# A change to a kernel

A Trainium2 kernel in Tile for eight cores. Each change is traced through the code before it is run; then its result is given, and at the end why.

## The inputs

From the reference program:

~~~python
kernel_name = 'mk_seq_preln_d2_jaxref_r8_9247a7'
~~~

The reference program's inputs, by name, type and shape, before any split over the cores:

~~~text
L0_attn_x: bfloat16 [16, 512, 128]
L0_attn_Wq: bfloat16 [128, 128]
L0_attn_bq: bfloat16 [128]
L0_attn_Wk: bfloat16 [128, 128]
L0_attn_bk: bfloat16 [128]
L0_attn_Wv: bfloat16 [128, 128]
L0_attn_bv: bfloat16 [128]
L0_attn_Wo: bfloat16 [128, 128]
L0_attn_bo: bfloat16 [128]
L0_ffn_rw1: bfloat16 [128, 512]
L0_ffn_rb1: bfloat16 [512]
L0_ffn_rw2: bfloat16 [512, 8]
L0_ffn_rb2: bfloat16 [8]
L0_ffn_W1: bfloat16 [8, 128, 512]
L0_ffn_b1: bfloat16 [8, 512]
L0_ffn_W2: bfloat16 [8, 512, 128]
L0_ffn_b2: bfloat16 [8, 128]
L1_attn_w_qkv: bfloat16 [128, 3072]
L1_attn_w_out: bfloat16 [1024, 128]
L1_attn_b_out: bfloat16 [128]
L1_attn_logit_scale: bfloat16 [16, 1, 1]
L1_ffn_phi_w: bfloat16 [2048, 128]
L1_ffn_phi_b: bfloat16 [2048]
L1_ffn_expert_w: bfloat16 [64, 128, 128]
L1_ffn_expert_b: bfloat16 [64, 128]
~~~

## The kernel

This version passes the check below. Parts that the changes do not touch are left out, as marked.

~~~python
import numpy as np
import ml_dtypes
from concourse import mybir
import concourse.bass as bass
from concourse.kernels.custom_comms.mesh import tile_mesh_allgather_device, tile_mesh_alltoall_device
BF = mybir.dt.bfloat16
F32 = mybir.dt.float32
HF = mybir.dt.float16
A = mybir.AluOpType
AF = mybir.ActivationFunctionType
AX = mybir.AxisListType
GROUPS = [list(range(8))]
LN2 = float(np.log(2.0))
LIM_A, LIM_L, LIM_S = 39.0, 75.0, 75.0
def input_shard_spec():
    c = ("core_a", "core_b", "hbm")
    return {
        "L0_attn_x": (c, None, None),
        "L1_ffn_expert_w": (c, None, None),
        "L1_ffn_expert_b": (c, None),
    }
def _consts():
    bf = ml_dtypes.bfloat16
    out = {}
    cols = []
    def put(name, a):
        a = np.asarray(a, np.float32)
        out[name] = (sum(x.shape[1] for x in cols), a.shape[1])
        cols.append(a)
    put("ident", np.eye(128))
    sel = np.zeros((128, 4, 4, 32))
# ... lines 32 to 45 left out
    rs = np.zeros((4, 2, 16, 2, 8, 2, 64))
# ... lines 47 to 53 left out
    pos = np.arange(512)
    tab = np.zeros((29, 2, 4, 512), np.float64)
    sel = np.zeros((29, 2, 4, 4, 32))
    for j in range(4):
        for a in range(7):
            sel[7 * j + a, :, :, j, 8 + a] = 1
        for g in range(4):
            for row, w, v in ((0, 1, pos - 63.5), (3, 0, -1.0 * pos)):
                r = slopes[4 * g + j] * np.sqrt(8.0) * v
                for s in range(3):
                    b = r.astype(bf).astype(np.float64)
                    r = r - b
                    tab[7 * j + row + s, w, g] = b
                    tab[7 * j + row + s, 1 - w, g] = 1
            tab[7 * j + 6, 1, g] = 1
    tab[28] = 1
    return out, c, tab.reshape(29, 4096).astype(bf), sel.reshape(29, 1024).astype(bf)
def kernel(tc, ins, outs):
    nc = tc.nc
    out = outs[0]
    idx, cnp, tabn, seln = _consts()
    cdram = nc.inline_tensor(cnp, name="kc_misc")
    tabd = nc.inline_tensor(tabn, name="kc_tab")
    seld = nc.inline_tensor(seln, name="kc_sel")
    V, S, G, T = nc.vector, nc.scalar, nc.gpsimd, nc.tensor
    mm = T.matmul
    with (
        tc.sbuf_pool(name="cst", bufs=1) as cp,
        tc.sbuf_pool(name="wrk", bufs=2) as wp,
        tc.psum_pool(name="ps", bufs=2) as pp,
    ):
        S.preload_act_table_set("natural_log_exp_and_others")
        def st_tile():
            return pp.tile([128, 2, 512], F32, name="st", tag="st", bufs=2)
        def mm_tile(dt=F32, shape=None):
            return pp.tile(shape or [128, 512], dt, name="mmt", tag="mm", bufs=2)
        def yb_tile(shape):
            return pp.tile(shape, F32, name="ybt", tag="yb", bufs=1)
        def acc_tile(dt=F32, shape=None):
            return pp.tile(shape or [128, 512], dt, name="acct", tag="acc", bufs=1)
        wz = cp.tile([128, 512], BF, name="wz")
        V.memset(wz[:], 0.0)
        def warm(n, tile_fn=mm_tile):
            ps = tile_fn(F32, [128, 512])
            with tc.high_priority(-1000000):
                for _ in range(n):
                    mm(ps[:], wz[:, 0:128], wz[:], start=True, stop=True)
        warm(44)
        x = [cp.tile([128, 4, 128], F32, name=f"x{b}") for b in range(2)]
        xin = cp.tile([128, 2, 4, 128], BF, name="xin")
        cst = cp.tile([128, cnp.shape[1]], BF, name="cst")
        wraw = cp.tile([128, 4, 128], BF, name="wraw")
        tab = wp.tile([29, 2, 4, 512], BF, name="tab", tag="e8", bufs=3)
        asel = wp.tile([29, 2, 4, 4, 32], BF, name="asel", tag="hx", bufs=4)
        def ldx(b):
            nc.sync.dma_start(out=xin[:, b], in_=ins["L0_attn_x"][b].rearrange("(p t) d -> p t d", t=4))
        def ldw(eng, i, n):
            eng.dma_start(out=wraw[:, i], in_=ins["L0_attn_" + n][:, :])
        nc1 = idx["rsel"][0]
        phr = wp.tile([128, 16, 128], BF, name="phr", tag="hx", bufs=4)
        ldx(0)
        S.dma_start(out=cst[:, 0:nc1], in_=cdram[:, 0:nc1])
        ldw(nc.sync, 0, "Wq")
        S.dma_start(out=asel[:].rearrange("p w g j d -> p (w g j d)"), in_=seld[:, :])
        ldw(nc.sync, 1, "Wk")
        S.dma_start(out=tab[:].rearrange("p w g f -> p (w g f)"), in_=tabd[:, :])
        ldx(1)
        ldw(nc.sync, 2, "Wv")
        for i, n in enumerate(("bq", "bk")):
            nc.sync.dma_start(out=asel[28:29, i, :, :, 0:8], in_=ins["L0_attn_" + n][:].rearrange("(o g j d) -> o g j d", o=1, g=4, d=8))
        nc.sync.dma_start(out=phr[:], in_=ins["L1_ffn_phi_w"][:, :].rearrange("(c p) d -> p c d", p=128))
        C = {k: cst[:, o:o + n] for k, (o, n) in idx.items()}
        ident = C["ident"]
        ident16 = cp.tile([128, 128], HF, name="ident16")
        V.tensor_copy(ident16[:], ident)
        brow = cp.tile([64, 128], BF, name="brow")
        G.memset(brow[:], 0.0)
        G.dma_start(out=brow[36:52], in_=ins["L1_ffn_phi_b"][:].rearrange("(a b) -> a b", b=128))
        G.dma_start(out=brow[54:55], in_=ins["L0_attn_bv"][:].rearrange("(a b) -> a b", b=128))
        rows = cp.tile([128, 3, 128], BF, name="rows")
        G.memset(rows[:], 0.0)
        ones = cp.tile([128, 128], BF, name="ones")
        G.memset(ones[:], 1.0)
        G.dma_start(out=rows[0:1, 0], in_=ins["L0_attn_bo"][:].rearrange("(a b) -> a b", a=1))
        G.dma_start(out=rows[0:1, 1], in_=ins["L1_attn_b_out"][:].rearrange("(a b) -> a b", a=1))
        G.dma_start(out=rows[0:1, 2, 0:8], in_=ins["L0_ffn_rb2"][:].rearrange("(a b) -> a b", a=1))
        b2r = cp.tile([16, 128], BF, name="b2r")
        G.memset(b2r[:], 0.0)
        G.dma_start(out=b2r[:].rearrange("(e s) d -> e s d", s=2)[:, 0], in_=ins["L0_ffn_b2"][:, :])
        lsb = cp.tile([128, 16], BF, name="lsb")
        G.dma_start(out=lsb[:], in_=ins["L1_attn_logit_scale"][:, :, :].rearrange("h a b -> (a b) h").to_broadcast([128, 16]))
        ebr = cp.tile([8, 128], BF, name="ebr")
        G.dma_start(out=ebr[:], in_=ins["L1_ffn_expert_b"][:, :])
        zd = nc.inline_tensor(np.zeros((1, 4096), ml_dtypes.bfloat16), name="kc_zero")
        W1r = wp.tile([128, 8, 512], BF, name="W1r", tag="e8", bufs=3)
        W1b = wp.tile([128, 8, 512], BF, name="W1b", tag="e8", bufs=3)
        rwr = wp.tile([128, 2, 512], BF, name="rwr", tag="pt", bufs=9)
# ... lines 151 to 159 left out
        rw2 = cp.tile([128, 4, 8], BF, name="rw2")
        nc.sync.dma_start(out=rw2[:], in_=ins["L0_ffn_rw2"][:, :].rearrange("(c p) e -> p c e", p=128))
        rw1 = cp.tile([128, 512], HF, name="rw1")
        W1 = cp.tile([128, 8, 512], HF, name="W1")
        W2 = cp.tile([128, 8, 4, 128], BF, name="W2")
        nc.sync.dma_start(out=W2[:], in_=ins["L0_ffn_W2"][:, :, :].rearrange("e (c p) d -> p e c d", p=128))
        wqkv = cp.tile([128, 3072], BF, name="wqkv")
        nc.sync.dma_start(out=wqkv[:], in_=ins["L1_attn_w_qkv"][:, :])
        wout = cp.tile([128, 8, 128], BF, name="wout")
        nc.sync.dma_start(out=wout[:], in_=ins["L1_attn_w_out"][:, :].rearrange("(c p) d -> p c d", p=128))
        ew = cp.tile([128, 8, 128], BF, name="ew")
        nc.sync.dma_start(out=ew[:], in_=ins["L1_ffn_expert_w"][:, :, :].rearrange("n d h -> d n h"))
        nc.sync.dma_start(out=cst[:, nc1:], in_=cdram[:, nc1:])
        epsT = cp.tile([128, 2], F32, name="epsT")
        V.memset(epsT[:, 0:1], 1e-5)
        V.memset(epsT[:, 1:2], 16.0 * LN2)
        eps, c16 = epsT[:, 0:1], epsT[:, 1:2]
        def layernorm(b, natural, src=None, aug=None, tile_fn=None, eng=None):
            src = x[b] if src is None else src
            st = wp.tile([128, 4, 6], F32, name="bnst", tag="bnst")
            mv = wp.tile([128, 4, 2], F32, name="bnmv", tag="bnmv")
            for t in range(4):
                V.bn_stats(st[:, t], src[:, t])
            for t in range(4):
                V.bn_aggr(mv[:, t], st[:, t])
            rs = wp.tile([128, 2, 4], F32, name="rs", tag="rs")
            S.activation(rs[:, 0], mv[:, :, 1], AF.Ln, bias=eps)
            S.activation(rs[:, 0], rs[:, 0], AF.Exp, scale=-0.5)
            V.scalar_tensor_tensor(rs[:, 1], mv[:, :, 0], -1.0, rs[:, 0], op0=A.mult, op1=A.mult)
            xn = wp.tile([128, 4, 128], HF, name="xn", tag="xn", bufs=2)
            for t in range(4):
                (eng or (V if t < 2 else G)).tensor_scalar(xn[:, t], src[:, t], rs[:, 0, t:t + 1], rs[:, 1, t:t + 1], op0=A.mult, op1=A.add)
            sv = None
            if aug:
                if aug == "keep":
                    sv = wp.tile([128, 4, 1], HF, name="sv", tag="sv")
                    G.tensor_copy(sv[:], xn[:, :, 127:128])
                G.memset(xn[:, :, 127:128], 1.0)
            ps = (tile_fn or mm_tile)(HF, [128, 4, 128])
            for t in range(4):
                T.transpose(ps[:, t], xn[:, t], ident16[:])
            if sv is not None:
                G.tensor_copy(xn[:, :, 127:128], sv[:])
            xnT = wp.tile([128, 512], HF, name="xnT", tag="xnT", bufs=3)
            if natural:
                V.tensor_copy(xnT[:].rearrange("d (p t) -> d t p", t=4), ps[:])
            else:
                V.tensor_copy(xnT[:].rearrange("d (t p) -> d t p", t=4), ps[:])
            return xn, xnT
        ln0 = [layernorm(b, True, xin[:, b], None, acc_tile, V) for b in range(2)]
        for b in range(2):
            G.tensor_copy(x[b][:], xin[:, b])
        wpad = cp.tile([128, 2, 512], BF, name="wpad")
        wT = cp.tile([128, 2, 128], BF, name="wT")
        for i in range(2):
            ps = mm_tile()
            mm(ps[:], wraw[:, i], C["selpad"], start=True, stop=True)
            V.tensor_copy(wpad[:, i], ps[:])
        bcol = cp.tile([128, 64], F32, name="bcol")
        ps = mm_tile(BF, [128, 64])
        T.transpose(ps[:], brow[:], ident[0:64, 0:64])
        V.tensor_copy(bcol[:], ps[:])
        scl = cp.tile([128, 16], F32, name="scl")
        V.tensor_scalar_min(scl[:], lsb[:], float(np.log(100.0)))
        S.activation(scl[:], scl[:], AF.Exp)
        phT = cp.tile([128, 16, 128], HF, name="phT")
        phr16 = wp.tile([128, 16, 128], HF, name="phr16", tag="hx", bufs=4)
        def phi_prep():
            phr16 = wp.tile([128, 16, 128], HF, name="phr16", tag="hx", bufs=4)
            G.tensor_tensor(phr16[:], phr[:], phr[:, :, 127:128].to_broadcast([128, 16, 128]), op=A.subtract)
            G.tensor_copy(phr16[:, :, 127:128], bcol[:, 36:52].rearrange("p (c o) -> p c o", o=1))
            for hf in range(2):
                ps = mm_tile(HF, [128, 8, 128])
                for c in range(8):
                    T.transpose(ps[:, c], phr16[:, hf * 8 + c], ident16[:])
                (S.copy if hf else V.tensor_copy)(phT[:, hf * 8:hf * 8 + 8], ps[:])
        def moe_prep():
            V.tensor_tensor(rw1[:], rwr[:, 0], rwr[:, 1], op=A.subtract)
            for e in range(8):
                V.tensor_tensor(W1[:, e], W1r[:, e], W1b[:, e], op=A.subtract)
        E = [cp.tile([128, 2, 512], BF, name=f"E{i}") for i in range(16)]
        va0 = [cp.tile([128, 4, 16, 9], HF, name=f"va0_{b}") for b in range(2)]
        xsend = cp.tile([128, 8, 256], BF, name="xsend")
        ET = [E[0:8], E[8:16]]
        qk0 = [[E[8 + 4 * b + g][:].bitcast(HF) for g in range(4)] for b in range(2)]
        fl = cp.tile([128, 4], F32, name="fl")
        nrm = yb_tile([128, 2, 2, 16, 4])
        for b in range(2):
            xn, xnT = ln0[b]
            for g in range(4):
                ps = st_tile()
                for i in range(2):
                    mm(ps[:, i], wpad[:, i, g * 128:(g + 1) * 128], xnT[:], start=True, stop=False)
                    mm(ps[:, i], asel[:, i, g].rearrange("p j d -> p (j d)"), tab[:, i, g], start=False, stop=True)
                (S.copy if g % 2 else V.tensor_copy)(qk0[b][g], ps[:])
                sq = wp.tile([128, 2, 512], BF, name="sq", tag="sq", bufs=2)
                if g % 2:
                    V.tensor_tensor(sq[:], qk0[b][g], qk0[b][g], op=A.mult)
                else:
                    S.activation(sq[:], qk0[b][g], AF.Square)
                for i in range(2):
                    for t in range(4):
                        mm(nrm[:, i, b, 4 * g + t], sq[:, i, t * 128:(t + 1) * 128], C["blk8"], start=True, stop=True)
            if b == 0:
                ps = mm_tile(BF, [128, 2, 128])
                for i in range(2):
                    T.transpose(ps[:, i], wraw[:, 2 + i], ident)
                V.tensor_copy(wT[:], ps[:])
            G.memset(va0[b][:, :, :, 8:9], 1.0)
            ps = acc_tile()
            for kb in range(4):
                mm(ps[:, kb * 128:(kb + 1) * 128], xnT[:, kb * 128:(kb + 1) * 128], wT[:, 0], start=True, stop=True)
            V.tensor_copy(va0[b][:, :, :, 0:8], ps[:].rearrange("p (k h d) -> p k h d", k=4, d=8))
        phi_prep()
        moe_prep()
        V.reduce_max(fl[:, 0:2], nrm[:].rearrange("p i b t h -> p i (b t h)"), axis=AX.X)
        V.reduce_max(fl[:, 2:3], scl[:], axis=AX.X)
        sqp = wp.tile([128, 2048], BF, name="sqp", tag="hx", bufs=4)
        fs = cp.tile([128, 2], F32, name="fs")
        S.activation(sqp[:], phr[:].rearrange("p c d -> p (c d)"), AF.Square, accum_out=fs[:, 0:1])
        S.activation(sqp[:, 0:16], bcol[:, 36:52], AF.Square, accum_out=fs[:, 1:2])
        V.tensor_tensor(fl[:, 3:4], fs[:, 0:1], fs[:, 1:2], op=A.add)
        flh = cp.tile([128, 4], BF, name="flh")
        V.tensor_copy(flh[:], fl[:])
        pf = mm_tile(BF, [1, 4, 128])
        for i in range(4):
            T.transpose(pf[:, i], flh[:, i:i + 1], ident)
        fm = cp.tile([1, 4], F32, name="fm")
        V.reduce_max(fm[:], pf[:], axis=AX.X)
# ... lines 289 to 292 left out
        flag = cp.tile([1, 1], mybir.dt.int32, name="flag")
        V.tensor_scalar(flag[:], fm[:, 3:4], 1.0, None, op0=A.is_gt)
        unsafe = nc.values_load(flag[0:1, 0:1], min_val=0, max_val=1)
        def l0_shift(b, g):
            qk = qk0[b][g]
            sh = wp.tile([128, 4, 4, 32], HF, name="sh", tag="sq", bufs=2)
            m = wp.tile([128, 4, 4], F32, name="m0", tag="bnst")
            G.memset(sh[:], 0.0)
            for qb in range(4):
                n = (qb + 1) * 128
                for j in range(4):
# ... lines 304 to 306 left out
                    sb = wp.tile([128, 512], F32, name="sb", tag="hx", bufs=4)
# ... lines 308 to 316 left out
        def l0_attn(b, slow=False):
            va = va0[b]
            ao = wp.tile([128, 4, 128], HF, name="ao0", tag="k1", bufs=5)
            def pv(g, pts):
                acc = acc_tile(F32, [128, 4, 4, 9])
                for j in range(4):
                    pt, s, h = pts[j // 2], j % 2, 4 * g + j
                    for qb in range(4):
                        for kb in range(qb + 1):
                            sl, o = (kb, (qb - kb) * 128) if kb < 3 else (2, 256)
                            mm(acc[:, qb, j], pt[sl][:, s, o:o + 128], va[:, kb, h], start=(kb == 0), stop=(kb == qb))
                rc = wp.tile([128, 4, 4, 1], F32, name="rc0", tag="rc0")
                V.reciprocal(rc[:], acc[:, :, :, 8:9])
                V.tensor_tensor(ao[:, :, g * 32:(g + 1) * 32].rearrange("p q (j d) -> p q j d", d=8), acc[:, :, :, 0:8],
                                rc[:].to_broadcast([128, 4, 4, 8]), op=A.mult)
            prev = None
            for g in range(4):
                qk = qk0[b][g]
                if slow:
                    l0_shift(b, g)
                pts = []
                for j2 in range(2):
                    pt = [wp.tile([128, 2, 512], BF, name="pt0", tag="pt", bufs=9) for _ in range(3)]
                    pts.append(pt)
                    for sl in range(3):
                        st = st_tile()
                        parts = ((sl, 0, 512 - 128 * sl),) if sl < 2 else ((2, 0, 256), (3, 256, 128))
                        w = 512 if sl == 0 else 384
                        for kb, o, n in parts:
                            for s in range(2):
                                r = 32 * (2 * j2 + s)
                                mm(st[:, s, o:o + n], qk[r:r + 16, 1, kb * 128:kb * 128 + 128], qk[r:r + 16, 0, kb * 128:512],
                                   start=True, stop=True, tile_position=(r, 0))
                        src = st
                        if slow:
                            src = wp.tile([128, 2, 512], F32, name="sc0", tag="hx", bufs=4)
                            V.tensor_scalar_min(src[:, :, 0:w], st[:, :, 0:w], 200.0)
                        S.activation(pt[sl][:, :, 0:w], src[:, :, 0:w], AF.Exp, scale=float(1 / np.sqrt(8.0)))
                        if sl < 2:
                            v, pat = pt[sl][:, :, 0:128], [[0, 2], [1, 128]]
                        else:
                            v, pat = pt[sl][:].rearrange("p s (a k) -> p s a k", k=256)[:, :, :, 0:128], [[0, 2], [0, 2], [1, 128]]
                        G.affine_select(out=v, in_=v, pattern=pat, compare_op=A.is_ge, fill=0.0, base=0, channel_multiplier=-1)
                    if j2 == 0 and prev is not None:
                        pv(g - 1, prev)
                    yield 2.3
                prev = pts
            pv(3, prev)
            ps = acc_tile(HF, [128, 4, 128])
            for qb in range(4):
                T.transpose(ps[:, qb], ao[:, qb], ident16[:])
            aoT = wp.tile([128, 512], HF, name="aoT0", tag="k1", bufs=5)
            V.tensor_scalar(aoT[:], ps[:].rearrange("p a b -> p (a b)"), bcol[:, 54:55], None, op0=A.add)
            ps = acc_tile(F32, [128, 4, 128])
            for t in range(4):
                mm(ps[:, t], ones[:], rows[:, 0], start=True, stop=False)
                mm(ps[:, t], aoT[:].rearrange("e (p t) -> e t p", t=4)[:, t], wT[:, 1], start=False, stop=True)
            V.tensor_tensor(x[b][:], x[b][:], ps[:], op=A.add)
            yield 2
        def moe(b, ract):
            xn, xnT = layernorm(b, False, None, "drop")
            yield 2
            hr = wp.tile([128, 4, 512], HF, name="hr", tag="hx", bufs=4)
            for c in range(4):
                ps = mm_tile()
                mm(ps[:], rw1[:, c * 128:(c + 1) * 128], xnT[:], start=True, stop=True)
                if c % 2:
                    V.tensor_scalar_max(hr[:, c], ps[:], 0.0)
                else:
                    S.activation(hr[:, c], ps[:], AF.Relu)
            yield 2
            ps = mm_tile(F32, [128, 4, 8])
            for t in range(4):
                mm(ps[:, t], ones[:], rows[:, 2, 0:8], start=True, stop=False)
                for c in range(4):
                    mm(ps[:, t], hr[:, c, t * 128:(t + 1) * 128], rw2[:, c], start=False, stop=(c == 3))
            if b == 0:
                warm(16, lambda dt, sh: yb_tile(sh))
            sc = wp.tile([128, 4, 8], F32, name="sc", tag="sc")
            V.tensor_copy(sc[:], ps[:])
            srt = wp.tile([128, 4, 8], F32, name="srt", tag="srt")
            for t in range(4):
                V.max(srt[:, t], sc[:, t])
            e = wp.tile([128, 4, 8], F32, name="ge", tag="ge")
            V.tensor_tensor(e[:], sc[:], srt[:, :, 0:1].to_broadcast([128, 4, 8]), op=A.subtract)
            S.activation(e[:], e[:], AF.Exp)
            mk = wp.tile([128, 4, 8], F32, name="gm", tag="gm")
            V.tensor_tensor(mk[:], sc[:], srt[:, :, 1:2].to_broadcast([128, 4, 8]), op=A.is_ge)
            V.tensor_tensor(e[:], e[:], mk[:], op=A.mult)
            sm = wp.tile([128, 4, 1], F32, name="gs", tag="gs")
            V.reduce_sum(sm[:].rearrange("p a b -> p (a b)"), e[:], axis=AX.X)
            V.reciprocal(sm[:], sm[:])
            gate = wp.tile([128, 4, 8], F32, name="gate", tag="gate")
            V.tensor_tensor(gate[:], e[:], sm[:].to_broadcast([128, 4, 8]), op=A.mult)
            gb = wp.tile([128, 4, 8, 2], HF, name="gb", tag="gb")
            V.tensor_copy(gb[:], gate[:].rearrange("p t (e o) -> p t e o", o=1).to_broadcast([128, 4, 8, 2]))
            ps = mm_tile(HF, [16, 4, 128])
            for t in range(4):
                T.transpose(ps[:, t], gb[:, t].rearrange("p e s -> p (e s)"), ident16[:])
            gT = wp.tile([16, 4, 128], HF, name="gT", tag="gT")
            V.tensor_copy(gT[:], ps[:])
            yield 2
            y = yb_tile([128, 4, 128])
            prev = None
            def second(ex, h):
                for t in range(4):
                    if ex == 0:
                        mm(y[:, t], gT[:, t], b2r[:], start=(t == 0), stop=False, skip_group_check=True)
                    for c in range(4):
                        mm(y[:, t], h[:, c, t * 128:(t + 1) * 128], W2[:, ex, c], start=False, stop=(ex == 7 and c == 3), skip_group_check=True)
            for ex in range(8):
                h = wp.tile([128, 4, 512], HF, name="hx", tag="hx", bufs=4)
                ps = mm_tile()
                mm(ps[:], C["rsel"][0:16, ex * 128:(ex + 1) * 128], gT[:].rearrange("e t p -> e (t p)"), start=True, stop=True)
                xg = wp.tile([128, 512], HF, name="xg", tag="xg", bufs=2)
                V.tensor_tensor(xg[:], xnT[:], ps[:], op=A.mult)
                for c in range(4):
                    ps = mm_tile()
                    mm(ps[:], W1[:, ex, c * 128:(c + 1) * 128], xg[:], start=True, stop=True)
                    if c not in ract[ex]:
                        V.tensor_scalar_max(h[:, c], ps[:], 0.0)
                    else:
                        S.activation(h[:, c], ps[:], AF.Relu)
                if prev is not None:
                    second(*prev)
                prev = (ex, h)
                yield 2.5
            second(*prev)
            V.tensor_tensor(x[b][:], x[b][:], y[:], op=A.add)
            yield 1
        def pair(wide):
            if wide:
                st = st_tile()
                return [st[:, 0], st[:, 1]], [(st, slice(0, 2))]
            p = [mm_tile(F32, [128, 1, 512]) for _ in range(2)]
            return [p[0][:, 0], p[1][:, 0]], [(p[0], slice(0, 1)), (p[1], slice(1, 2))]
        def l1_pre(b, res, wide):
            xn, xnT = layernorm(b, False, tile_fn=acc_tile if wide else None)
            yield 3
            va = [wp.tile([128, 16, 65], HF, name="va1", tag="va1", bufs=8) for _ in range(4)]
            qk = [ET[b][i][:].bitcast(HF) for i in range(8)]
            res += [va, qk]
            ss = (acc_tile(F32, [128, 2, 8, 8]) if wide else yb_tile([128, 2, 8, 8]))
            for i in range(8):
                ps, parts = pair(wide)
                for w in range(2):
                    mm(ps[w], wqkv[:, w * 1024 + i * 128:w * 1024 + i * 128 + 128], xnT[:], start=True, stop=True)
                sq = wp.tile([128, 2, 512], BF, name="sq", tag="sq", bufs=2)
                for p, w in parts:
                    if i % 2 == 0:
                        V.tensor_copy(qk[i][:, w], p[:])
                        S.activation(sq[:, w], p[:], AF.Square)
                    else:
                        S.copy(qk[i][:, w], p[:])
                if i % 2:
# ... lines 472 to 484 left out
            rn = wp.tile([128, 2, 8, 8], F32, name="rn", tag="rn")
# ... lines 486 to 490 left out
            r4 = wp.tile([128, 4, 2, 32], BF, name="r4", tag="r4")
# ... lines 492 to 499 left out
            rT = wp.tile([64, 512], BF, name="rT", tag="rT")
            V.tensor_copy(rT[:], ps[:].rearrange("p a b -> p (a b)"))
            yield 3
            for i in range(8):
# ... lines 504 to 507 left out
                    mm(ps[w], C["rsel"][r:r + 32, o:o + 128], rT[r:r + 32], start=True, stop=True, tile_position=(r, 0))
                for p, w in parts:
                    if i % 2 == 0:
                        V.tensor_tensor(qk[i][:, w], qk[i][:, w], p[:], op=A.mult)
                    else:
                        sq = wp.tile([128, 2, 512], HF, name="sq", tag="sq", bufs=2)
# ... lines 514 to 516 left out
        def l1_attn(b, res, slow=False):
            va, qk = res
            ao = wp.tile([128, 4, 1024], HF, name="ao1", tag="e8", bufs=3)
            def pv(i, pts):
                for s in range(2):
                    h = 2 * i + s
                    acc = acc_tile(F32, [128, 4, 65])
                    for qb in range(4):
                        for kb in range(4):
                            mm(acc[:, qb], pts[kb][:, s, qb * 128:(qb + 1) * 128], va[kb][:, h], start=(kb == 0), stop=(kb == 3))
                    rc = wp.tile([128, 4, 1], F32, name="rc1", tag="rc1")
                    V.reciprocal(rc[:], acc[:, :, 64:65])
                    V.tensor_tensor(ao[:, :, h * 64:(h + 1) * 64], acc[:, :, 0:64], rc[:].to_broadcast([128, 4, 64]), op=A.mult)
            prev = None
            for i in range(8):
                pts = []
                if slow:
                    mrow = wp.tile([1, 2, 512], HF, name="mrow", tag="sq", bufs=2)
                    for s in range(2):
                        r = 64 * s
                        m = wp.tile([128, 4], F32, name="m1", tag="bnst")
                        for qb in range(4):
                            ps = mm_tile()
                            mm(ps[:], qk[i][r:r + 64, 0, qb * 128:(qb + 1) * 128], qk[i][r:r + 64, 1], start=True, stop=True, tile_position=(r, 0))
                            V.reduce_max(m[:, qb:qb + 1], ps[:], axis=AX.X)
                        mh = wp.tile([128, 4], HF, name="m1h", tag="bnmv")
                        V.tensor_scalar_mul(mh[:], m[:], -1.0)
                        ps = mm_tile(HF, [1, 4, 128])
                        for qb in range(4):
                            T.transpose(ps[:, qb], mh[:, qb:qb + 1], ident16[:])
                        V.tensor_copy(mrow[:, s], ps[:].rearrange("p a b -> p (a b)"))
                for kb in range(4):
                    st = st_tile()
                    for s in range(2):
                        r = 64 * s
                        mm(st[:, s], qk[i][r:r + 64, 1, kb * 128:(kb + 1) * 128], qk[i][r:r + 64, 0], start=True, stop=not slow, tile_position=(r, 0))
                    if slow:
                        for s in range(2):
                            mm(st[:, s], ones[0:1], mrow[:, s], start=False, stop=True)
                    pt = wp.tile([128, 2, 512], BF, name="pt1", tag="pt", bufs=9)
                    S.activation(pt[:], st[:], AF.Exp)
                    pts.append(pt)
                if prev is not None:
                    pv(*prev)
                prev = (i, pts)
                yield 3.7
            pv(*prev)
            po = acc_tile(F32, [128, 4, 128])
            for t in range(4):
                ps = mm_tile(HF, [128, 8, 128])
                for c in range(8):
                    T.transpose(ps[:, c], ao[:, t, c * 128:(c + 1) * 128], ident16[:])
                aoT = wp.tile([128, 8, 128], HF, name="aoT1", tag="aoT1")
                S.copy(aoT[:], ps[:])
                mm(po[:, t], ones[:], rows[:, 1], start=True, stop=False)
                for c in range(8):
                    mm(po[:, t], aoT[:, c], wout[:, c], start=False, stop=(c == 7))
            V.tensor_tensor(x[b][:], x[b][:], po[:], op=A.add)
            yield 5
        xt32 = []
        def slow_logits(xnT, t, k):
            ps = mm_tile()
            mm(ps[:], xnT[:, t * 128:(t + 1) * 128], phT[:, 4 * k:4 * k + 4].rearrange("p c s -> p (c s)"), start=True, stop=True)
            return ps[:].rearrange("p (n q) -> p n q", q=32)
        def soft(b, slow=False):
            ETs = ET[b]
            xn, xnT = layernorm(b, False, None, "keep")
            if b == 0:
                xt32.append(wp.tile([128, 16, 128], F32, name="xt32", tag="e8", bufs=3))
            yield 3
            if slow:
                mC = wp.tile([128, 4, 32], F32, name="mC", tag="rC")
                for t in range(4):
                    for k in range(4):
                        mk = wp.tile([128, 32], F32, name="mk", tag="bnst")
                        V.reduce_max((mk if k else mC[:, t])[:], slow_logits(xnT, t, k).rearrange("p n q -> p q n"), axis=AX.X)
                        if k:
                            V.tensor_tensor(mC[:, t], mC[:, t], mk[:], op=A.max)
                mCh = wp.tile([128, 4, 4, 32], HF, name="mCh", tag="k1", bufs=5)
# ... lines 596 to 599 left out
                mCT = wp.tile([128, 512], HF, name="mCT", tag="k1", bufs=5)
                V.tensor_copy(mCT[:], ps[:].rearrange("p a b -> p (a b)"))
            for k in range(4):
                for c2 in range(2):
# ... lines 604 to 608 left out
                    if slow:
                        src = wp.tile([128, 2, 512], F32, name="le", tag="hx", bufs=4)
# ... lines 611 to 614 left out
                D = wp.tile([128, 4, 512], BF, name="D", tag="hx", bufs=4)
                if slow:
                    for t in range(4):
                        L = slow_logits(xnT, t, k)
                        md = wp.tile([128, 2, 16, 1], F32, name="md", tag="rD")
                        V.reduce_max(md[:, 0].rearrange("p n o -> p (n o)"), L, axis=AX.X)
                        sb = wp.tile([128, 16, 32], F32, name="sbd", tag="hx", bufs=4)
# ... lines 622 to 626 left out
                else:
                    SD = mm_tile(F32, [128, 4, 16])
# ... lines 629 to 631 left out
                    rD = wp.tile([128, 4, 16], F32, name="rD", tag="rD")
# ... lines 633 to 650 left out
        def soft_c(b):
            et = ET[b]
            SC = mm_tile(F32, [128, 4, 32])
            for t in range(4):
                for c in range(16):
                    mm(SC[:, t], et[c // 2][:, c % 2, t * 128:(t + 1) * 128], C["sel32"], start=(c == 0), stop=(c == 15))
            rC = wp.tile([128, 4, 32], F32, name="rC", tag="rC")
            V.reciprocal(rC[:], SC[:])
            rCh = wp.tile([128, 4, 4, 32], BF, name="rCh", tag="k1", bufs=5)
            V.tensor_copy(rCh[:], rC[:].rearrange("p t (o q) -> p t o q", o=1).to_broadcast([128, 4, 4, 32]))
            ps = mm_tile(BF, [128, 4, 128])
            for t in range(4):
                T.transpose(ps[:, t], rCh[:, t].rearrange("p a b -> p (a b)"), ident)
            rcb = wp.tile([128, 1, 512], BF, name="rcb", tag="k1", bufs=5)
            V.tensor_copy(rcb[:, 0], ps[:].rearrange("p a b -> p (a b)"))
            yield 2
            for q in range(8):
                V.tensor_tensor(et[q][:], et[q][:], rcb[:].to_broadcast([128, 2, 512]), op=A.mult)
            yield 5
        def fast():
            xt32.clear()
            res = [[], []]
            half, quarter = (1, 3), (3,)
            streams = [
                [("A0", l0_attn(0), ()), ("A1", l0_attn(1), ()), ("P0", l1_pre(0, res[0], True), ("M0",)),
                 ("L0", l1_attn(0, res[0]), ()), ("L1", l1_attn(1, res[1]), ("P1",))],
                [("M0", moe(0, [quarter] * 8), ("A0",)), ("M1", moe(1, [half] * 8), ("A1",)), ("P1", l1_pre(1, res[1], False), ()),
                 ("S0", soft(0), ("L0",)), ("C0", soft_c(0), ()), ("S1", soft(1), ("L1",))],
            ]
            clock, done = [0.0, 0.0], set()
            while any(streams):
                ready = [i for i in range(2) if streams[i] and set(streams[i][0][2]) <= done]
                i = min(ready, key=lambda k: clock[k])
                name, gen, _ = streams[i][0]
                if len(ready) == 1 and streams[1 - i]:
                    clock[1 - i] = max(clock[1 - i], clock[i])
                try:
                    clock[i] += next(gen)
                except StopIteration:
                    done.add(name)
                    streams[i].pop(0)
        def slow():
            xt32.clear()
            for b in range(2):
                r = []
                for st in (l0_attn(b, True), moe(b, [(3,)] * 8), l1_pre(b, r, True), l1_attn(b, r, True), soft(b, True)):
                    for _ in st:
                        pass
            for _ in soft_c(0):
                pass
        with tc.If(unsafe == 0) as cond:
            fast()
        with cond.Else():
            slow()
        recv = wp.tile([128, 8, 256], BF, name="recv", tag="hx", bufs=4)
        tile_mesh_alltoall_device(tc, recv[:], xsend[:], "R P S F -> S P R F", replica_groups=GROUPS)
        for _ in soft_c(1):
            pass
        ps = mm_tile(F32, [128, 2, 128])
        for r in range(8):
            mm(ps[:].rearrange("p a b -> p (a b)"), ident, recv[:, r], start=(r == 0), stop=(r == 7))
        xt = cp.tile([128, 2, 128], F32, name="xt")
        V.tensor_scalar(xt[:], ps[:], -33000.0, 65000.0, op0=A.max, op1=A.min)
        st = cp.tile([128, 2, 6], F32, name="xst")
        mv = cp.tile([128, 2, 2], F32, name="xmv")
# ... lines 716 to 719 left out
        rs = cp.tile([128, 2], F32, name="xrs")
# ... lines 721 to 727 left out
        xh = cp.tile([128, 2, 128], BF, name="xh")
        V.tensor_scalar(xh[:], xt[:], -2.0, 1.0, op0=A.mult, op1=A.add)
        ps = mm_tile(BF, [128, 2, 128])
        for c in range(2):
            T.transpose(ps[:, c], xh[:, c], ident)
        xhT = cp.tile([128, 256], BF, name="xhT")
        V.tensor_copy(xhT[:], ps[:].rearrange("p a b -> p (a b)"))
        ymine = cp.tile([128, 2, 128], BF, name="ymine")
        for c in range(2):
# ... lines 737 to 742 left out
            yb = cp.tile([128, 128], F32, name=f"yb{c}")
            V.tensor_copy(yb[:], pe[:])
            V.tensor_tensor(ymine[:, c], ps[:], yb[:], op=A.add)
        yall = wp.tile([128, 8, 256], BF, name="yall", tag="hx", bufs=4)
        tile_mesh_allgather_device(tc, yall[:], ymine[:].rearrange("p a b -> p (a b)"), "R P F -> S P R F", replica_groups=GROUPS)
        omine = cp.tile([128, 2, 512], BF, name="omine")
        for b in range(2):
# ... lines 750 to 755 left out
            oall = wp.tile([128, 8, 512], BF, name="oall", tag="e8", bufs=3)
# ... lines 757 to 760 left out
~~~

## The check

Each version is built for the chip and then run in the instruction-level simulator with its race detector on. The run must end, and the outputs must be finite and agree with the reference within bounds. A version can fail by a data race, a semaphore race, a deadlock, NaN or inf, wrong values, a read of memory that it has not written, or a refusal by the build. The simulator fills memory that was never written with NaN and refuses most reads of bytes that still belong to an earlier tile. Tile gives a tile its slot at its first write; tiles of one tag take their slots in the order in which the code first writes them, while other ready work may be reordered; a deadlock over slots is found when the kernel is built.

## Change 1, to the kernel above

~~~diff
--- before.py
+++ after.py
@@ -67,7 +67,8 @@
                     tab[7 * j + row + s, 1 - w, g] = 1
             tab[7 * j + 6, 1, g] = 1
     tab[28] = 1
-    return out, c, tab.reshape(29, 4096).astype(bf), sel.reshape(29, 1024).astype(bf)
+    sel = np.concatenate([sel, np.zeros((99,) + sel.shape[1:])])
+    return out, c, tab.reshape(29, 4096).astype(bf), sel.reshape(128, 1024).astype(bf)
 def kernel(tc, ins, outs):
     nc = tc.nc
     out = outs[0]
@@ -103,8 +104,8 @@
         xin = cp.tile([128, 2, 4, 128], BF, name="xin")
         cst = cp.tile([128, cnp.shape[1]], BF, name="cst")
         wraw = cp.tile([128, 4, 128], BF, name="wraw")
-        tab = wp.tile([29, 2, 4, 512], BF, name="tab", tag="e8", bufs=3)
-        asel = wp.tile([29, 2, 4, 4, 32], BF, name="asel", tag="hx", bufs=4)
+        tab = wp.tile([128, 2, 4, 512], BF, name="tab", tag="e8", bufs=3)
+        asel = wp.tile([128, 2, 4, 4, 32], BF, name="asel", tag="hx", bufs=4)
         def ldx(b):
             nc.sync.dma_start(out=xin[:, b], in_=ins["L0_attn_x"][b].rearrange("(p t) d -> p t d", t=4))
         def ldw(eng, i, n):
@@ -116,7 +117,8 @@
         ldw(nc.sync, 0, "Wq")
         S.dma_start(out=asel[:].rearrange("p w g j d -> p (w g j d)"), in_=seld[:, :])
         ldw(nc.sync, 1, "Wk")
-        S.dma_start(out=tab[:].rearrange("p w g f -> p (w g f)"), in_=tabd[:, :])
+        V.memset(tab[:], 0.0)
+        S.dma_start(out=tab[0:29].rearrange("p w g f -> p (w g f)"), in_=tabd[:, :])
         ldx(1)
         ldw(nc.sync, 2, "Wv")
         for i, n in enumerate(("bq", "bk")):
@@ -125,7 +127,6 @@
         C = {k: cst[:, o:o + n] for k, (o, n) in idx.items()}
         ident = C["ident"]
         ident16 = cp.tile([128, 128], HF, name="ident16")
-        V.tensor_copy(ident16[:], ident)
         brow = cp.tile([64, 128], BF, name="brow")
         G.memset(brow[:], 0.0)
         G.dma_start(out=brow[36:52], in_=ins["L1_ffn_phi_b"][:].rearrange("(a b) -> a b", b=128))
@@ -174,21 +175,26 @@
         V.memset(epsT[:, 0:1], 1e-5)
         V.memset(epsT[:, 1:2], 16.0 * LN2)
         eps, c16 = epsT[:, 0:1], epsT[:, 1:2]
-        def layernorm(b, natural, src=None, aug=None, tile_fn=None, eng=None):
-            src = x[b] if src is None else src
+        def ln_stats(src):
             st = wp.tile([128, 4, 6], F32, name="bnst", tag="bnst")
             mv = wp.tile([128, 4, 2], F32, name="bnmv", tag="bnmv")
             for t in range(4):
                 V.bn_stats(st[:, t], src[:, t])
             for t in range(4):
                 V.bn_aggr(mv[:, t], st[:, t])
+            return mv
+        def ln_rs(mv):
             rs = wp.tile([128, 2, 4], F32, name="rs", tag="rs")
             S.activation(rs[:, 0], mv[:, :, 1], AF.Ln, bias=eps)
             S.activation(rs[:, 0], rs[:, 0], AF.Exp, scale=-0.5)
             V.scalar_tensor_tensor(rs[:, 1], mv[:, :, 0], -1.0, rs[:, 0], op0=A.mult, op1=A.mult)
+            return rs
+        def layernorm(b, aug=None, tile_fn=None):
+            src = x[b]
+            rs = ln_rs(ln_stats(src))
             xn = wp.tile([128, 4, 128], HF, name="xn", tag="xn", bufs=2)
             for t in range(4):
-                (eng or (V if t < 2 else G)).tensor_scalar(xn[:, t], src[:, t], rs[:, 0, t:t + 1], rs[:, 1, t:t + 1], op0=A.mult, op1=A.add)
+                (V if t < 3 else G).tensor_scalar(xn[:, t], src[:, t], rs[:, 0, t:t + 1], rs[:, 1, t:t + 1], op0=A.mult, op1=A.add)
             sv = None
             if aug:
                 if aug == "keep":
@@ -201,27 +207,32 @@
             if sv is not None:
                 G.tensor_copy(xn[:, :, 127:128], sv[:])
             xnT = wp.tile([128, 512], HF, name="xnT", tag="xnT", bufs=3)
-            if natural:
+            V.tensor_copy(xnT[:].rearrange("d (t p) -> d t p", t=4), ps[:])
+            return xn, xnT
+        wpad = cp.tile([128, 2, 512], BF, name="wpad")
+        wT = cp.tile([128, 2, 128], BF, name="wT")
+        ln0, rs0 = [], []
+        with tc.manual_schedule(engines={nc.vector.engine, nc.scalar.engine}):
+            st0 = [ln_stats(xin[:, b]) for b in range(2)]
+            V.tensor_copy(ident16[:], ident)
+            for b in range(2):
+                rs0.append(ln_rs(st0[b]))
+                xn = wp.tile([128, 4, 128], HF, name="xn", tag="xn", bufs=2)
+                for t in range(4):
+                    V.tensor_scalar(xn[:, t], xin[:, b, t], rs0[b][:, 0, t:t + 1], rs0[b][:, 1, t:t + 1], op0=A.mult, op1=A.add)
+                if b == 0:
+                    for i in range(2):
+                        ps = mm_tile()
+                        mm(ps[:], wraw[:, i], C["selpad"], start=True, stop=True)
+                        V.tensor_copy(wpad[:, i], ps[:])
+                ps = acc_tile(HF, [128, 4, 128])
+                for t in range(4):
+                    T.transpose(ps[:, t], xn[:, t], ident16[:])
+                xnT = wp.tile([128, 512], HF, name="xnT", tag="xnT", bufs=3)
                 V.tensor_copy(xnT[:].rearrange("d (p t) -> d t p", t=4), ps[:])
-            else:
-                V.tensor_copy(xnT[:].rearrange("d (t p) -> d t p", t=4), ps[:])
-            return xn, xnT
-        ln0 = [layernorm(b, True, xin[:, b], None, acc_tile, V) for b in range(2)]
+                ln0.append((xn, xnT))
         for b in range(2):
             G.tensor_copy(x[b][:], xin[:, b])
-        wpad = cp.tile([128, 2, 512], BF, name="wpad")
-        wT = cp.tile([128, 2, 128], BF, name="wT")
-        for i in range(2):
-            ps = mm_tile()
-            mm(ps[:], wraw[:, i], C["selpad"], start=True, stop=True)
-            V.tensor_copy(wpad[:, i], ps[:])
-        bcol = cp.tile([128, 64], F32, name="bcol")
-        ps = mm_tile(BF, [128, 64])
-        T.transpose(ps[:], brow[:], ident[0:64, 0:64])
-        V.tensor_copy(bcol[:], ps[:])
-        scl = cp.tile([128, 16], F32, name="scl")
-        V.tensor_scalar_min(scl[:], lsb[:], float(np.log(100.0)))
-        S.activation(scl[:], scl[:], AF.Exp)
         phT = cp.tile([128, 16, 128], HF, name="phT")
         phr16 = wp.tile([128, 16, 128], HF, name="phr16", tag="hx", bufs=4)
         def phi_prep():
@@ -250,6 +261,7 @@
                 ps = st_tile()
                 for i in range(2):
                     mm(ps[:, i], wpad[:, i, g * 128:(g + 1) * 128], xnT[:], start=True, stop=False)
+                for i in range(2):
                     mm(ps[:, i], asel[:, i, g].rearrange("p j d -> p (j d)"), tab[:, i, g], start=False, stop=True)
                 (S.copy if g % 2 else V.tensor_copy)(qk0[b][g], ps[:])
                 sq = wp.tile([128, 2, 512], BF, name="sq", tag="sq", bufs=2)
@@ -270,6 +282,13 @@
             for kb in range(4):
                 mm(ps[:, kb * 128:(kb + 1) * 128], xnT[:, kb * 128:(kb + 1) * 128], wT[:, 0], start=True, stop=True)
             V.tensor_copy(va0[b][:, :, :, 0:8], ps[:].rearrange("p (k h d) -> p k h d", k=4, d=8))
+        bcol = cp.tile([128, 64], F32, name="bcol")
+        ps = mm_tile(BF, [128, 64])
+        T.transpose(ps[:], brow[:], ident[0:64, 0:64])
+        V.tensor_copy(bcol[:], ps[:])
+        scl = cp.tile([128, 16], F32, name="scl")
+        V.tensor_scalar_min(scl[:], lsb[:], float(np.log(100.0)))
+        S.activation(scl[:], scl[:], AF.Exp)
         phi_prep()
         moe_prep()
         V.reduce_max(fl[:, 0:2], nrm[:].rearrange("p i b t h -> p i (b t h)"), axis=AX.X)
@@ -330,6 +349,7 @@
                 V.tensor_tensor(ao[:, :, g * 32:(g + 1) * 32].rearrange("p q (j d) -> p q j d", d=8), acc[:, :, :, 0:8],
                                 rc[:].to_broadcast([128, 4, 4, 8]), op=A.mult)
             prev = None
+            fill = None if slow else yb_tile([128, 512])
             for g in range(4):
                 qk = qk0[b][g]
                 if slow:
@@ -357,6 +377,10 @@
                         else:
                             v, pat = pt[sl][:].rearrange("p s (a k) -> p s a k", k=256)[:, :, :, 0:128], [[0, 2], [0, 2], [1, 128]]
                         G.affine_select(out=v, in_=v, pattern=pat, compare_op=A.is_ge, fill=0.0, base=0, channel_multiplier=-1)
+                        if fill is not None and (b == 0 or g < 2):
+                            with tc.high_priority(-200):
+                                for _ in range(2):
+                                    mm(fill[:, 0:w], wz[:, 0:128], pt[sl][:, 0, 0:w], start=True, stop=True)
                     if j2 == 0 and prev is not None:
                         pv(g - 1, prev)
                     yield 2.3
@@ -373,25 +397,24 @@
                 mm(ps[:, t], aoT[:].rearrange("e (p t) -> e t p", t=4)[:, t], wT[:, 1], start=False, stop=True)
             V.tensor_tensor(x[b][:], x[b][:], ps[:], op=A.add)
             yield 2
-        def moe(b, ract):
-            xn, xnT = layernorm(b, False, None, "drop")
+        route = [None, None]
+        def router(b, tf):
+            xn, xnT = layernorm(b, "drop", tf)
             yield 2
             hr = wp.tile([128, 4, 512], HF, name="hr", tag="hx", bufs=4)
             for c in range(4):
-                ps = mm_tile()
+                ps = tf()
                 mm(ps[:], rw1[:, c * 128:(c + 1) * 128], xnT[:], start=True, stop=True)
                 if c % 2:
                     V.tensor_scalar_max(hr[:, c], ps[:], 0.0)
                 else:
                     S.activation(hr[:, c], ps[:], AF.Relu)
             yield 2
-            ps = mm_tile(F32, [128, 4, 8])
+            ps = tf(F32, [128, 4, 8])
             for t in range(4):
                 mm(ps[:, t], ones[:], rows[:, 2, 0:8], start=True, stop=False)
                 for c in range(4):
                     mm(ps[:, t], hr[:, c, t * 128:(t + 1) * 128], rw2[:, c], start=False, stop=(c == 3))
-            if b == 0:
-                warm(16, lambda dt, sh: yb_tile(sh))
             sc = wp.tile([128, 4, 8], F32, name="sc", tag="sc")
             V.tensor_copy(sc[:], ps[:])
             srt = wp.tile([128, 4, 8], F32, name="srt", tag="srt")
@@ -410,12 +433,15 @@
             V.tensor_tensor(gate[:], e[:], sm[:].to_broadcast([128, 4, 8]), op=A.mult)
             gb = wp.tile([128, 4, 8, 2], HF, name="gb", tag="gb")
             V.tensor_copy(gb[:], gate[:].rearrange("p t (e o) -> p t e o", o=1).to_broadcast([128, 4, 8, 2]))
-            ps = mm_tile(HF, [16, 4, 128])
+            ps = tf(HF, [16, 4, 128])
             for t in range(4):
                 T.transpose(ps[:, t], gb[:, t].rearrange("p e s -> p (e s)"), ident16[:])
             gT = wp.tile([16, 4, 128], HF, name="gT", tag="gT")
             V.tensor_copy(gT[:], ps[:])
             yield 2
+            route[b] = (xnT, gT)
+        def moe(b, ract):
+            xnT, gT = route[b]
             y = yb_tile([128, 4, 128])
             prev = None
             def second(ex, h):
@@ -424,12 +450,18 @@
                         mm(y[:, t], gT[:, t], b2r[:], start=(t == 0), stop=False, skip_group_check=True)
                     for c in range(4):
                         mm(y[:, t], h[:, c, t * 128:(t + 1) * 128], W2[:, ex, c], start=False, stop=(ex == 7 and c == 3), skip_group_check=True)
+            def gated(ex):
+                ps = mm_tile()
+                mm(ps[:], C["rsel"][0:16, ex * 128:(ex + 1) * 128], gT[:].rearrange("e t p -> e (t p)"), start=True, stop=True)
+                xg = wp.tile([128, 512], HF, name="xg", tag="xg", bufs=3)
+                V.tensor_tensor(xg[:], xnT[:], ps[:], op=A.mult)
+                return xg
+            xgs = [gated(0)]
             for ex in range(8):
                 h = wp.tile([128, 4, 512], HF, name="hx", tag="hx", bufs=4)
-                ps = mm_tile()
-                mm(ps[:], C["rsel"][0:16, ex * 128:(ex + 1) * 128], gT[:].rearrange("e t p -> e (t p)"), start=True, stop=True)
-                xg = wp.tile([128, 512], HF, name="xg", tag="xg", bufs=2)
-                V.tensor_tensor(xg[:], xnT[:], ps[:], op=A.mult)
+                if ex < 7:
+                    xgs.append(gated(ex + 1))
+                xg = xgs[ex]
                 for c in range(4):
                     ps = mm_tile()
                     mm(ps[:], W1[:, ex, c * 128:(c + 1) * 128], xg[:], start=True, stop=True)
@@ -451,7 +483,7 @@
             p = [mm_tile(F32, [128, 1, 512]) for _ in range(2)]
             return [p[0][:, 0], p[1][:, 0]], [(p[0], slice(0, 1)), (p[1], slice(1, 2))]
         def l1_pre(b, res, wide):
-            xn, xnT = layernorm(b, False, tile_fn=acc_tile if wide else None)
+            xn, xnT = layernorm(b, tile_fn=acc_tile if wide else None)
             yield 3
             va = [wp.tile([128, 16, 65], HF, name="va1", tag="va1", bufs=8) for _ in range(4)]
             qk = [ET[b][i][:].bitcast(HF) for i in range(8)]
@@ -580,7 +612,7 @@
             return ps[:].rearrange("p (n q) -> p n q", q=32)
         def soft(b, slow=False):
             ETs = ET[b]
-            xn, xnT = layernorm(b, False, None, "keep")
+            xn, xnT = layernorm(b, "keep")
             if b == 0:
                 xt32.append(wp.tile([128, 16, 128], F32, name="xt32", tag="e8", bufs=3))
             yield 3
@@ -672,9 +704,10 @@
             res = [[], []]
             half, quarter = (1, 3), (3,)
             streams = [
-                [("A0", l0_attn(0), ()), ("A1", l0_attn(1), ()), ("P0", l1_pre(0, res[0], True), ("M0",)),
+                [("A0", l0_attn(0), ()), ("A1", l0_attn(1), ()), ("R1", router(1, acc_tile), ()), ("P0", l1_pre(0, res[0], True), ("M0",)),
                  ("L0", l1_attn(0, res[0]), ()), ("L1", l1_attn(1, res[1]), ("P1",))],
-                [("M0", moe(0, [quarter] * 8), ("A0",)), ("M1", moe(1, [half] * 8), ("A1",)), ("P1", l1_pre(1, res[1], False), ()),
+                [("R0", router(0, mm_tile), ("A0",)), ("M0", moe(0, [quarter] * 4 + [half] * 4), ()), ("M1", moe(1, [half] * 8), ("R1",)),
+                 ("P1", l1_pre(1, res[1], False), ()),
                  ("S0", soft(0), ("L0",)), ("C0", soft_c(0), ()), ("S1", soft(1), ("L1",))],
             ]
             clock, done = [0.0, 0.0], set()
@@ -693,7 +726,7 @@
             xt32.clear()
             for b in range(2):
                 r = []
-                for st in (l0_attn(b, True), moe(b, [(3,)] * 8), l1_pre(b, r, True), l1_attn(b, r, True), soft(b, True)):
+                for st in (l0_attn(b, True), router(b, mm_tile), moe(b, [(3,)] * 8), l1_pre(b, r, True), l1_attn(b, r, True), soft(b, True)):
                     for _ in st:
                         pass
             for _ in soft_c(0):
~~~

### Trace

1. Hunks in the diff's order.
 - `_consts`: `sel` gains 99 zero rows; `seld` becomes 128 x 1024.
 - `tab` (tag e8) and `asel` (tag hx) go from 29 to 128 partitions.
 - `V.memset(tab[:], 0.0)` is added; the table DMA now targets `tab[0:29]`.
 - The `ident16` copy moves down.
 - `layernorm` is split into `ln_stats`/`ln_rs`; three V slices and one G slice replace two and two.
 - The `ln0` and `wpad` work moves into `tc.manual_schedule` over V and S.
 - `bcol` and `scl` move behind the projection loop.
 - Projection matmuls are regrouped over the two banks of `st`.
 - `l0_attn` gets `fill` in tag yb (bufs=1).
 - `moe` is split into `router(b, tf)` and `moe`; the yb warm-up is removed; `gated` runs one expert ahead; xg bufs go from 2 to 3.
 - Streams: R0, R1 and new dependencies; the slow list gains `router`.

2. Shapes of the padded operands. `sel` is (29,2,4,4,32); with (99,2,4,4,32) it is (128,2,4,4,32), and 2·4·4·32 = 1024, so the reshape holds. The asel DMA writes all 128 rows; the bias DMAs then overwrite row 28, columns 0:8 of each j, as before. Is every byte of `tab` written before the K=128 matmul? The memset writes all 128 rows, then `tab[0:29]` is overwritten by the DMA from the 29 x 4096 `tabd`. Memset and DMA overlap on one tile, so they are ordered as write after write, and the matmul depends on both. Rows 29..127 multiply 0 by 0. Bytes per partition are unchanged (8 KiB and 2 KiB).

3. Regrouped matmuls. `st` is [128,2,512] F32, so `ps[:, 0]` and `ps[:, 1]` are two 2 KiB banks. The order is start into bank 0, start into bank 1, accumulate into bank 0, accumulate into bank 1. Does the second start clear the first group's bits? The Trainium skill's PSUM page gives the zero region of a `first_mm` matmul as the one bank that it writes. The banks differ, so both sums survive.

4. `manual_schedule` block. The V order is: stats of b=0 and b=1, `V.tensor_copy(ident16[:], ident)`, the combined op for rs(0), four tensor_scalar, two wpad copies, the xnT(0) copy, then rs(1), four tensor_scalar, the xnT(1) copy. Can a fixed V order wait on later V work? The ident16 copy waits only on the cst DMA. The rs(0) op waits on S Ln and Exp, which need `mv` (earlier on V) and `eps` (memset above the block). The wpad copies wait on matmuls that need wraw, cst and an mm slot; the warm-up tile has only PE accessors. The xnT(0) copy waits on transposes of xn(0) by ident16, both earlier. Transposes for b=1 need the single acc slot, freed by the xnT(0) copy, also earlier. Tags bnst, bnmv and rs have two slots with two tiles each. There is no backward wait. The exact semantics of the call are not visible in the printed lines.

5. Moved definitions. `bcol` is read in `phi_prep()`, in the second Square, and at `bcol[:, 54:55]` in `l0_attn`; all run after its new place. `scl` is first read at `V.reduce_max(fl[:, 2:3], scl[:])`, later still. `ident16` is first read by the transposes in the block, after its copy. `wpad` and `wT` are allocated before the block. No old use of `layernorm` remains with the old arguments: the calls are `(b, "drop", tf)`, `(b, tile_fn=...)` and `(b, "keep")`.

6. Fill operands. For sl=0, w=512; for sl=1 and sl=2, w=384. The activation writes `pt[sl][:, :, 0:w]` and fill reads `pt[sl][:, 0, 0:w]`, so no unwritten byte is read. wz and pt are both BF, and the output is F32 of at most 512 columns. The fill tile is never read. nrm held the yb slot before; its reader `V.reduce_max(fl[:, 0:2], ...)` is ahead of the If, so the slot can be released.

7. Does fill of A1 still have writes after y of M0 takes the only yb slot? Clocks: A0 makes eight yields of 2.3 and one of 2, so both clocks stand at 20.4, and the tie goes to stream 0.
 - A1 g0 j2=0 → 22.7.
 - R0 layernorm → 22.4, hr → 24.4.
 - A1 g0 j2=1 → 25.0.
 - R0 gates → 26.4.
 - A1 g1 j2=0 → 27.3.
 - R0 ends and sets `route[0]`; M0 ex=0 → 28.9. `prev` is None, so y is not written.
 - A1 g1 j2=1 (27.3) → 29.6; this is the last fill write because of `g < 2`.
 - M0 ex=1 (28.9) calls `second(0, h)`: the first y write.
 The order of first writes is fill0, fill1, y0, and fill1 has no access behind y0. The margin is one step, but the order is deterministic. A1 g1 needs nothing from M0, so there is no cycle.

8. Does fill hold pt slots? Nine pt tiles are live at j2=0 of g before `pv(g-1, prev)`. Each fill matmul precedes its tile's pv in code and needs only the tile itself plus yb. At g=1, j2=1 the new pt tiles take slots whose pv readers are already issued in code. Bufs=9 still suffices.

9. Streams. R1 waits for nothing beyond A1; P0 waits for M0; M1 waits for R1; P1 follows M1; L1 waits for P1; S0 waits for L0. While P0 is blocked, R1 is already done and stream 1 can move, so `ready` is never empty.

10. Router and moe slots. R1 uses acc tiles one at a time, after A1's last acc and before P0's; M0 uses only mm and yb. xnT (bufs=3): R0's lives to `gated(7)` of M0, R1's to M1's, P0's starts after M0, so at most two or three are live. gT: the default of two, one per b. hx (4): h(ex-1), h(ex) and R1's hr make three. xg: `gated(ex+1)` with xg(ex) makes two of three. `moe` reads `route[b]` only when its generator starts, which is after R0 or R1 has finished. y(1) first writes after y(0) was added into `x[0]`; P1's yb tile follows M1.

11. Values. ract for M0 is four `(3,)` and four `(1, 3)`; both branches are Relu. The first y matmul keeps `start=(t == 0)`. Each t has its own columns, so the others overwrite cleared bits. Removing `warm(16, ...)` removes no data.

12. Space. PSUM: st 4 banks, mm 2, yb 1, acc 1, in total 8 as before. SBUF grows by one xg buffer, 1 KiB per partition; the full sum cannot be formed because parts are left out.

13. Slow path. `fill` is None. `router(b, mm_tile)` precedes `moe(b, ...)` for each b, and hr, xnT and gT run in sequence. Left-out lines of `l0_shift`, `l1_pre` and `soft` are not touched by the change.

14. Weighing. No certain fault was met. The riskiest new access is `mm(fill[:, 0:w], ...)` in A1 against y of M0 in the one yb slot; it is closed by `if fill is not None and (b == 0 or g < 2)` together with the clock order in step 7. What remains open is SBUF tightness by 1 KiB and the manual-schedule call. The forecast is that the version passes.

Verdict before the run: it passes the check (chance of passing: 85 in 100).

### Result

The version passed the check.

## Why change 1 passed

A near version read memory that it had not written, or went out of bounds:

~~~text
concourse.bass_interp.WorkerFailure: Worker process crashed during simulation: 1 (exit code 1), 2 (exit code 1), 3 (exit code 1), 4 (exit code 1), 5 (exit code 1), 6 (exit code 1), 7 (exit code 1), 8 (exit code 1)
Worker 1 raised RuntimeError: Attempt to read data for sbuf tensor pt0_532 (id: 84) accessed memory that's partially uninitialized
(The other workers' errors are in this exception's `raised`, and on stderr.)
~~~

From that version to this one:

~~~diff
--- before.py
+++ after.py
@@ -381,5 +381,5 @@
                             with tc.high_priority(-200):
                                 for _ in range(2):
-                                    mm(fill[:], wz[:, 0:128], pt[sl][:, 0], start=True, stop=True)
+                                    mm(fill[:, 0:w], wz[:, 0:128], pt[sl][:, 0, 0:w], start=True, stop=True)
                     if j2 == 0 and prev is not None:
                         pv(g - 1, prev)
~~~

The place where this change could most easily have broken is the operand of the filler matmuls in `l0_attn`. The `st` parts for `sl` = 0 cover 512 columns; for `sl` = 1 they cover 384, and for `sl` = 2 they cover 256 + 128 = 384. The activation writes only `pt[sl][:, :, 0:w]`, and `G.affine_select` only rewrites columns inside that range. So columns 384 to 511 of a `pt0` tile with `sl` = 1 or 2 are never written.

The near version read `pt[sl][:, 0]`, all 512 columns. Its message says that a read of `pt0_532` met memory that is "partially uninitialized". It names no instruction, but the filler matmul is the only line that differs, and the version with that line narrowed to `w` passed, so the filler matmul is the reader. The passing line, `mm(fill[:, 0:w], wz[:, 0:128], pt[sl][:, 0, 0:w], start=True, stop=True)`, stops both the read and the output at `w`. The deciding rule is the check's own: a plain matmul may read only written bytes. That `wz` is zero and `fill` is never read does not excuse the read.

Another new sharing is the single yb slot. Counted by the clocks, the last write to `fill` in A1 is traced before the first `y` write of M0, so the slot passes on forwards.

On a chip. No chip run of this version is shown, and a pass in the simulator leaves that open.

The trace in hindsight. The forecast was right. Step 6 decided it: it set `w` = 512 and 384 beside the activation's `0:w` and found the fill read inside it. Step 7's clocks recount to 20.4, 22.7, 25.0, 27.3 and 29.6 for stream 0, and to 22.4, 24.4, 26.4 and 28.9 for stream 1. The nine `pt` tiles, eight PSUM banks and 1 KiB for xg also recount. Step 4 rested on a guess about `tc.manual_schedule`; the pass shows that the build accepts this order. It also settles the SBUF total left open in step 12. Step 13 covered a slow arm: not run, as far as the result shows.

To carry over. When filler or warm-up matmuls are added over tiles that other code fills, compare the columns they read with the columns written on each loop trip, even if the result is discarded. If their output tile shares a one-slot tag, also count which first write comes next.
